# A change to a kernel

A Trainium2 kernel in raw Bass. Each change is traced through the code before it is run; then its result is given, and at the end why.

## The inputs

From the reference program:

~~~python
kernel_name = 'mk_vit_tower_cls_d1_tok_img256_r4_d1f86f'
~~~

The reference program's inputs, by name, type and shape:

~~~text
x: float32 [64, 64, 64, 1]
cls_tok: float32 [1, 1, 64]
L0_tok_p_w: float32 [3, 32]
L0_tok_p_b: float32 [32]
L0_tok_fw1: float32 [4, 32, 32, 12, 12, 2]
L0_tok_fw2: float32 [4, 32, 32, 12, 12, 2]
L0_tok_w_w: float32 [4, 32, 32]
L0_tok_w_b: float32 [4, 32]
L0_tok_bn_g: float32 [4, 32]
L0_tok_bn_b: float32 [4, 32]
L0_tok_q_w: float32 [32, 1]
L0_tok_q_b: float32 [1]
L0_attn_kln_weight: float32 [8, 1, 8]
L0_attn_kln_bias: float32 [8, 1, 8]
L0_attn_vln_weight: float32 [8, 1, 8]
L0_attn_vln_bias: float32 [8, 1, 8]
L0_ffn_router_w: float32 [8, 64]
L0_ffn_w1: float32 [8, 64, 64]
L0_ffn_b1: float32 [8, 64]
L0_ffn_w2: float32 [8, 64, 64]
L0_ffn_b2: float32 [8, 64]
~~~

## The kernel

This version passes the check below. Parts that the changes do not touch are left out, as marked.

~~~python
import numpy as np
import concourse.bass as bass
from concourse import mybir
from contextlib import ExitStack
BATCH, SIDE, CHANNELS, LAYERS = 64, 64, 32, 4
KX_HALF, KY = 12, 12
KX = 2 * KX_HALF
POSITIONS = SIDE * SIDE
QUAD = 4
QUADS = BATCH // QUAD
PAIRS = QUADS // 2
FEATURE_ROWS = 3
BN_EPS = 1e-5
HEADS, HEAD_DIM = 8, 8
DIM = HEADS * HEAD_DIM
EXPERTS = 8
TOKENS = SIDE + 1
LN_EPS = 1e-5
SLOTS = BATCH // 2 + 1
# ... lines 20 to 49 left out
def shape_tables():
# ... lines 51 to 55 left out
    ident = np.eye(128, dtype=np.float32)
# ... lines 57 to 59 left out
    heads = (head[:, None] == head[None, :]).astype(np.float32) / np.float32(TOKENS)
    heads = np.concatenate([heads, heads])
# ... lines 62 to 65 left out
def tower_kernel(nc, images, p_rows, p_cols, mode_w, conv_w, layer_cols, q_cols, cls_tok, head_rows,
# ... lines 67 to 70 left out
    AX = mybir.AxisListType
    raw_d = nc.dram_tensor("raw_maps", [LAYERS, QUADS, 128, POSITIONS], fp32, kind="Internal").ap()
    mixed_d = nc.dram_tensor("mixed_modes", [2 * KX, KY // 2, CHANNELS, 2 * BATCH], fp32, kind="Internal").ap()
    half_d = nc.dram_tensor("half_inverse", [KY * 2, 4, 16, BATCH * CHANNELS], fp32, kind="Internal").ap()
    tok_d = nc.dram_tensor("token_maps", [BATCH, 8, 512], fp32, kind="Internal").ap()
    ctx = ExitStack()
    with ctx:
        def sem(name):
# ... lines 79 to 92 stand in the diff
        at_part = take(2 * 48 * CHANNELS)
        at_w = take(2 * KX * 64)
        at_w2 = take(KX * 64)
        at_img = take(POSITIONS)
        at_half = take(2 * 2048)
        vin = [view(at_in + s * POSITIONS, POSITIONS) for s in range(2)]
        vmap = [view(at_map + s * POSITIONS, POSITIONS) for s in range(2)]
        modes = view(at_modes, KX * KY * BATCH).rearrange("p (y x b) -> p y x b", y=KY, x=KX)
        part = [view(at_part + s * 48 * CHANNELS, 48 * CHANNELS).rearrange("p (k c) -> p k c", c=CHANNELS)
# ... lines 102 to 120 left out
        ident, average, image_of = masks[:, 0:128], masks[:, 128:256], masks[:, 256:288]
        head_mask, falling = masks[:, 288:352], masks[:, 352:360]
# ... lines 123 to 136 left out
        qbias = view(take(1), 1)
        eps_col = view(take(1), 1)
        hrow = [view(at_map + s * 1024, 1024) for s in range(2)]
        tables_in = sem("tables_in")
        zeroed = sem("zeroed")
        grids_in = sem("grids_in")
        layer_in = sem("layer_in")
        t_ready = sem("t_ready")
        t_prod = sem("t_prod")
        e_copied = sems("e_copied")
        ld = [sems("ld_a"), sems("ld_b")]
        relu_done = sem("relu_done")
        transposed = sem("transposed")
        dft_full = sem("dft_full")
        part_a, part_v = sem("part_a"), sem("part_v")
        xs_full = sem("xs_full")
        modes_a, modes_v = sem("modes_a"), sem("modes_v")
        w_in = sems("w_in", 4)
        signed = sem("signed")
# ... lines 156 to 167 left out
        bn_v, bn_p, bn_s = sem("bn_v"), sem("bn_p"), sem("bn_s")
        bn_ready = sem("bn_ready")
        vchain = sem("vchain")
        proj_full, proj_ev, proj_st = sems("proj_full"), sems("proj_ev"), sems("proj_st")
        passed = sem("passed")
        from_one = [dft_full, xs_full, modes_a, modes_v, *out_ev, *stat_done, *map_st, *proj_ev, *proj_st]
        def past(n):
            return n + 1
        at_tail = at_small - 4 * SLOTS - 3 * SLOTS * HEADS
# ... lines 177 to 205 stand in the diff
        ln_sum, ln_root = sem("ln_sum"), sem("ln_root")
        n1_ready, kv_ready = sem("n1_ready"), sem("kv_ready")
# ... lines 208 to 223 stand in the diff
        def wait_full(eng, k):
# ... lines 225 to 352 stand in the diff
                    begin(k)
                    for c in range(0, n, 512):
                        w = min(512, n - c)
                        last = nc.tensor.matmul(ps[:, bank(k) + c // 512, 0:w], pick[0:24, 128 * p:128 * p + 128],
                                                combt[0:24, at + c:at + c + w], start=True, stop=True)
# ... lines 358 to 427 stand in the diff
            fall = falling.unsqueeze(1).broadcast_to([128, SLOTS, EXPERTS])
            logits = ps[:, bank(J_LOG), 0:SLOTS * EXPERTS]
            link(nc.vector.reduce_max(s1, e3(logits), AX.X))
            nc.vector.tensor_tensor(e3(g1), e3(logits), wide(s1), ALU.subtract).then_inc(job_ev[J_LOG % 2], 1)
            wait_evacuated(dve, J_LOG)
            dve.wait_ge(exp_out, 1)
            link(nc.vector.reduce_sum(s1, e3(g2), AX.X))
# ... lines 435 to 442 stand in the diff
            link(nc.vector.tensor_tensor(first, key, wide(s2), ALU.is_equal))
            link(nc.vector.scalar_tensor_tensor(out=other, in0=first, scalar=-2.0, in1=e3(g1), op0=ALU.mult,
                                                op1=ALU.add))
            link(nc.vector.reduce_max(s3, other, AX.X))
            link(nc.vector.tensor_tensor(flag, other, wide(s3), ALU.is_equal))
            link(nc.vector.tensor_tensor(key, flag, fall, ALU.mult))
            link(nc.vector.reduce_max(s2, key, AX.X))
# ... lines 450 to 454 left out
            link(nc.vector.reciprocal(s2, s4))
            link(nc.vector.tensor_tensor(flag, key, wide(s2), ALU.mult))
            def three(value, rest, half, outs):
                link(nc.vector.tensor_copy(half, value))
                link(nc.vector.tensor_copy(outs[0], half))
                link(nc.vector.tensor_tensor(rest, value, half, ALU.subtract))
                link(nc.vector.tensor_copy(half, rest))
# ... lines 462 to 470 stand in the diff
                    wait_full(dve, k)
# ... lines 472 to 481 stand in the diff
        def raw_half(l, q, h):
            if isinstance(l, int) and isinstance(q, int):
                return raw_d[l, q, :, 2048 * h:2048 * h + 2048]
            return raw_d[bass.ds(l, 1), bass.ds(q, 1), :, 2048 * h:2048 * h + 2048].rearrange("a b p n -> (a b p) n")
        def half(tile, h):
            return tile[:, 2048 * h:2048 * h + 2048]
        def y_step(l, q):
# ... lines 489 to 500 left out
        def _(sp):
            for s in from_one:
                sp.sem_inc(s, 1)
            for dst, src in ((img[0:BATCH, :], images), (fy.rearrange("p h n -> p (h n)"), fy_d), (fx, fx_d),
                             (ix[0:96, :], ix_d), (iy[0:96, :], iy_d), (masks, masks_d), (qcols, q_cols),
                             (pcol[0:32, :], p_cols), (p0, p_rows[0:1, :].broadcast_to([128, 32]))):
                sp.dma_start(dst, src).then_inc(tables_in, 16)
            sp.wait_ge(zeroed, 4)
            sp.dma_start(img[BATCH:BATCH + FEATURE_ROWS, :], grids_d).then_inc(grids_in, 16)
            sp.dma_start(prow[BATCH:BATCH + FEATURE_ROWS, :], p_rows[1:4, :]).then_inc(grids_in, 16)
            def layer_tables(l):
                for j in range(QUAD):
                    src = conv_w[l] if isinstance(l, int) else \
                        conv_w[bass.ds(l, 1), :, :].rearrange("a c o -> (a c) o")
                    sp.dma_start(wbd[32 * j:32 * j + 32, 32 * j:32 * j + 32], src).then_inc(layer_in, 16)
                src = layer_cols[l] if isinstance(l, int) else \
                    layer_cols[bass.ds(l, 1), :, :].rearrange("a p n -> (a p) n")
                sp.dma_start(lcols, src).then_inc(layer_in, 16)
            def weights(l, ky):
                src = mode_w[l, ky] if isinstance(l, int) else \
# ... lines 521 to 523 left out
            def mix(l):
# ... lines 525 to 540 left out
                sp.wait_ge(dft_full, past(2 * y_step(l, QUADS)))
                apart(sp)
                weights(l, 3)
                for p in range(KY // 2):
# ... lines 545 to 547 left out
                    for m in range(2):
                        for ri in range(2):
                            k = ri * KX + m * KX_HALF
                            sp.dma_start(mixed_d[k:k + KX_HALF, p, :, :].rearrange("k o n -> o k n"),
                                         view(at_map + POSITIONS + p % 2 * 1536, 1536)
                                         [64 * m + 32 * ri:64 * m + 32 * ri + 32]
                                         .rearrange("o (k n) -> o k n", n=2 * BATCH)).then_inc(mix_st[p % 2], 16)
# ... lines 555 to 564 left out
            def g_load(q, s):
                for x in range(4):
                    src = half_d[:, x, :, bass.ds(q * 128, 128)]
                    sp.dma_start(gtile[s][24 * x:24 * x + 24], src).then_inc(g_in[s], 16)
            def input_load(l, q, s, h):
                sp.dma_start(half(vin[s], h), raw_half(l - 1, q, h)).then_inc(ld[s][h], 16)
            def output_pass(l, first):
# ... lines 572 to 578 left out
                def steps(it, more):
                    for s in range(2):
                        q = 2 * it + s
                        for h in range(2):
                            if more:
                                sp.wait_ge(out_full[h], QUADS * l + q + 1)
# ... lines 585 to 590 left out
                            sp.wait_ge(out_ev[h], past(QUADS * l + q + 1))
# ... lines 592 to 595 left out
            def spectrum_pass(l):
                for s in range(2):
                    sp.wait_ge(map_st[s], past(32 * PAIRS * l))
# ... lines 599 to 608 left out
                sp.wait_ge(transposed, y_step(l, QUADS - 2) + 1)
# ... lines 610 to 612 left out
                sp.wait_ge(transposed, y_step(l, QUADS - 1) + 1)
# ... lines 614 to 620 left out
                spectrum_pass(l)
                layer_tables(l)
                mix(l)
                output_pass(l, False)
            for s in range(2):
                sp.wait_ge(map_st[s], past(32 * PAIRS * LAYERS))
# ... lines 627 to 646 stand in the diff
            def part_evac(l, q, s, c):
                for h in range(2):
                    act.wait_ge(dft_full, past(2 * c + h + 1))
                    if h == 0 and not isinstance(c, int):
                        act.wait_ge(xs_full, past(x_step(l, q) - 1))
                    for ri in range(2):
                        src = ps[0:64, 2 * h:2 * h + 2, 0:384].rearrange("p b (c n) -> p n b c", c=4)
# ... lines 654 to 657 left out
            def modes_evac(q, s, c):
                act.wait_ge(xs_full, past(c + 1))
                for j in range(2):
                    for ri in range(2):
                        src = ps[32 * j:32 * j + 32, 4 + 2 * s:6 + 2 * s, 0:288]\
                            .rearrange("p h (y r x) -> p h y r x", y=6, r=2)[:, :, :, ri, :]
                        dst = modes[32 * ri:32 * ri + 32, :, :, bass.ds(QUAD * q + j, 1)]\
# ... lines 665 to 688 left out
            def map_evac(l, it, s, h):
                act.wait_ge(out_full[h], QUADS * l + 2 * it + s + 1)
                if h == 0:
                    act.wait_ge(map_st[s], past(32 * (PAIRS * l + it)))
                    act.wait_ge(stat_done[s], past(PAIRS * l + it))
                nc.scalar.copy(half(vmap[s], h).rearrange("p (b n) -> p b n", b=4), ps[:, 4 * h:4 * h + 4, :])\
                    .then_inc(out_ev[h], 1)
            def norm_root(l):
                act.wait_ge(bn_p, 2 * l + 2)
                nc.scalar.activation(tiny[:, 3:4], ps[:, 1, 0:1], ACT.Sqrt, bias=eps_col).then_inc(bn_s, 1)
            act.wait_ge(zeroed, 5)
            part_evac(0, 0, 0, 0)
            act.wait_ge(xs_full, past(1))
            nc.scalar.copy(spect[:, 0:288], ps[:, 4, 0:288]).then_inc(modes_a, 1)
# ... lines 703 to 711 left out
            with act.Fori(1, LAYERS) as l:
                act.wait_ge(bn_ready, l)
# ... lines 714 to 740 left out
                        if not last or n < 4:
                            relu(2 * l - 1, it + n // 4, n % 4 // 2, n % 2)
                with act.Fori(0, PAIRS - 1) as it:
                    output(l, it, False)
                output(l, PAIRS - 1, True)
                norm_root(l)
# ... lines 747 to 758 stand in the diff
            def y_transform(l, q, s, c):
                pe.wait_ge(transposed, c + 1)
                blocks = vmap[s].rearrange("p (h d m) -> p h d m", h=2, d=16)
                for h in range(2):
                    if not isinstance(c, int):
                        pe.wait_ge(part_a, 2 * c + h - 1)
# ... lines 765 to 770 left out
            def x_transform(l, q, s, c, x):
                pe.wait_ge(part_a, 2 * c + 2)
                pe.wait_ge(part_v, 2 * c + 2)
                if not isinstance(x, int):
                    pe.wait_ge(modes_a, past(x - 1))
                    pe.wait_ge(modes_v, past(x - 1))
# ... lines 777 to 781 left out
            def mix(l):
                pe.wait_ge(modes_a, past(x_step(l, QUADS)))
                pe.wait_ge(modes_v, past(x_step(l, QUADS)))
                for what, n in MIX_ORDER:
# ... lines 786 to 797 left out
                    else:
                        pe.wait_ge(kx_in[n % 2], 32 * (RING // 2 * l + n // 2 + 1))
                        rows = kxin[n % 2][0:96].rearrange("k (o e b) -> k e b o", e=2, b=BATCH)
# ... lines 801 to 807 left out
            def map_out(l, it, s, stationary, source, ready):
                for h in range(2):
                    ready(h)
                    pe.wait_ge(out_ev[h], past(QUADS * l + 2 * it + s))
# ... lines 812 to 819 left out
                    if h == 0:
                        pe.wait_ge(g_in[s], 64 * (PAIRS * l + it + 1))
# ... lines 822 to 826 left out
            def norm_sums(l):
                for h in range(2):
                    pe.wait_ge(out_ev[h], past(QUADS * (l + 1)))
# ... lines 830 to 842 left out
            pe.wait_ge(modes_a, past(1))
            pe.wait_ge(modes_v, past(1))
            with pe.Fori(0, PAIRS) as it:
                for s in range(2):
                    pe.wait_ge(e_copied[s], it + 1)
                    pe.wait_ge(modes_a, past(2 * it + s))
# ... lines 849 to 892 left out
        def _(dve):
            links = [0]
            def link(ins):
                links[0] += 1
                ins.then_inc(vchain, 1)
                dve.wait_ge(vchain, links[0])
            def part_evac(l, q, s, c):
                for h in range(2):
# ... lines 901 to 903 left out
                    for ri in range(2):
                        src = ps[64:128, 2 * h:2 * h + 2, 0:384].rearrange("p b (c n) -> p n b c", c=4)
# ... lines 906 to 909 left out
            def modes_evac(q, s, c):
                dve.wait_ge(xs_full, past(c + 1))
                for j in range(2, 4):
                    for ri in range(2):
                        src = ps[32 * j:32 * j + 32, 4 + 2 * s:6 + 2 * s, 0:288]\
                            .rearrange("p h (y r x) -> p h y r x", y=6, r=2)[:, :, :, ri, :]
                        dst = modes[32 * ri:32 * ri + 32, :, :, bass.ds(QUAD * q + j, 1)]\
# ... lines 917 to 1064 left out
def laid_out(x, cls_tok, L0_tok_p_w, L0_tok_p_b, L0_tok_fw1, L0_tok_fw2, L0_tok_w_w, L0_tok_w_b, L0_tok_bn_g,
# ... lines 1066 to 1073 left out
    cols = np.stack([a(L0_tok_w_b), a(L0_tok_bn_g), a(L0_tok_bn_b)], axis=2)
# ... lines 1075 to 1101 left out
~~~

## The check

Each version is built for the chip and then run in the instruction-level simulator with its race detector on. The run must end, and the outputs must be finite and agree with the reference within bounds. A version can fail by a data race, a semaphore race, a deadlock, NaN or inf, wrong values, a read of memory that it has not written, or a refusal by the build. The simulator fills memory that was never written with NaN and refuses most reads of bytes that still belong to an earlier tile.

## Change 1, to the kernel above

~~~diff
--- before.py
+++ after.py
@@ -79,14 +79,21 @@
             return ctx.enter_context(nc.semaphore(name))
         def sems(name, n=2):
             return [sem(f"{name}{i}") for i in range(n)]
-        arena = ctx.enter_context(nc.sbuf_tensor("arena", [128, 53000], fp32))
+        with nc.sbuf_tensor("inputs", [128, 2 * POSITIONS], fp32) as inputs:
+            pass
+        PARTS_R = SLOTS * 128 + 2 * 512 + 2 * EXPERTS
+        parts_r = ctx.enter_context(nc.sbuf_tensor("parts_r", [128, PARTS_R], mybir.dt.float32r))
+        ctx.enter_context(nc.sbuf_tensor("rest_of_inputs", [128, 2 * POSITIONS - PARTS_R], fp32))
+        arena = ctx.enter_context(nc.sbuf_tensor("arena", [128, 53000 - 2 * POSITIONS], fp32))
         ps = ctx.enter_context(nc.psum_tensor("ps", [128, 8, 512], fp32))
         top = [0]
         def take(n):
             top[0] += n
             return top[0] - n
         def view(at, n):
-            return arena[:, at:at + n]
+            if at + n <= 2 * POSITIONS:
+                return inputs[:, at:at + n]
+            return arena[:, at - 2 * POSITIONS:at - 2 * POSITIONS + n]
         at_in = take(2 * POSITIONS)
         at_map = take(2 * POSITIONS)
         at_modes = take(KX * KY * BATCH)
@@ -177,29 +184,40 @@
         COLS = SLOTS * DIM
         MAPS = (BATCH // 2) * DIM
         TCOLS = SLOTS * 128
-        top[0] = 0
         tok = lambda n=COLS: view(take(n), n)
         as_slots = lambda t: t.rearrange("p (s d) -> p s d", d=DIM)
         as_heads = lambda t: t.rearrange("p (g d) -> p g d", d=HEAD_DIM)
-        h0, n1, dev, sq, kk, vk, hsum, h1, n2 = (tok() for _ in range(9))
+        bf16, fp32r = mybir.dt.bfloat16, mybir.dt.float32r
+        top[0] = at_map + 2048
+        h0, n1, dev, sq, kk, vk, hsum = (tok() for _ in range(7))
         n1t = view(take(TCOLS), TCOLS)
-        kvm = view(take(4096), 4096)
-        hid = [view(take(TCOLS), TCOLS) for _ in range(EXPERTS // 2)]
-        clsrow = hid[0][:, 0:4096]
+        hid = [n1t] + [view(take(TCOLS), TCOLS) for _ in range(EXPERTS // 2 - 1)]
         hrows = view(take(256), 256)
         router = view(take(EXPERTS), EXPERTS)
         w1 = view(take(512), 512)
         w2 = view(take(256), 256).rearrange("p (e d) -> p e d", d=DIM)
         b1 = view(take(4), 4)
         b2 = view(take(DIM), DIM)
-        clso = view(take(DIM), DIM)
-        bf16 = mybir.dt.bfloat16
         combt = view(take(TCOLS // 2), TCOLS // 2).bitcast(bf16)
         picks = view(take(512), 512)
         pick = view(take(256), 256).bitcast(bf16)
         b2p = [view(take(DIM // 2), DIM // 2).bitcast(bf16) for _ in range(3)]
         assert top[0] <= at_tail
-        comb3 = kk[:, 1320:2112].rearrange("p (s e) -> p s e", e=24)
+        h1, n2 = kk, vk
+        at_kk = at_map + 2048 + 4 * COLS
+        outt = view(at_kk, 2048 + 128)
+        top[0] = 0
+        def take_r(n):
+            at = take(n)
+            return parts_r[:, at:at + n]
+        n2r = take_r(TCOLS)
+        w1h, w1l, rth, rtl = take_r(512), take_r(512), take_r(EXPERTS), take_r(EXPERTS)
+        assert top[0] == PARTS_R
+        kvm = hid[1][:, 0:4096]
+        kvc = view(take(DIM), DIM)
+        clst = view(take(DIM), DIM)
+        assert top[0] <= at_map
+        comb3 = h0[:, 1320:2112].rearrange("p (s e) -> p s e", e=24)
         s1, s2, s3, s4 = (view(at_tail + SLOTS * i, SLOTS) for i in range(4))
         g1, g2, g3 = (view(at_tail + 4 * SLOTS + SLOTS * HEADS * i, SLOTS * HEADS) for i in range(3))
         tok_in = sem("tok_in")
@@ -208,16 +226,21 @@
         n2_ready = sem("n2_ready")
         job_full = sems("job_full")
         job_ev = sems("job_ev")
-        cls_in = sem("cls_in")
+        tok_st = sem("tok_st")
+        n2_high = sem("n2_high")
+        parted = sem("parted")
         exp_out = sem("exp_out")
         split_ready = sem("split_ready")
         out_ready = sem("out_ready")
         stored = sem("stored")
-        (J_N1T, J_N1T2, J_N1C, J_KV, J_KV2, J_CLS, J_CLS2, J_ATT, J_N2T, J_N2T2, J_N2C, J_LOG) = range(12)
-        J_UP = 12
-        J_CT = J_UP + 12
-        J_BC = J_CT + 3
+        (J_N1T, J_N1T2, J_N1C, J_KVC, J_KV, J_KV2, J_ATT, J_ATT2, J_CLS, J_CLST, J_N2T, J_N2T2, J_N2C, J_LOG,
+         J_UP) = range(15)
+        J_CT = J_UP + 9
+        J_BC = J_CT + 6
         J_OUT = J_BC + 12
+        def up_job(p, i):
+            return J_UP + 3 * p + i + (3 if p == 3 else 0)
+        QUARTER = BATCH // 8
         PARTS = ((0, 2048), (2048, 2048), (4096, 128))
         def bank(k):
             return 4 * (k % 2)
@@ -225,128 +248,166 @@
             eng.wait_ge(job_full[k % 2], k // 2 + 1)
         def wait_evacuated(eng, k):
             eng.wait_ge(job_ev[k % 2], k // 2 + 1)
-        def sync_tokens(sp):
-            for s in range(2):
-                sp.wait_ge(proj_st[s], past(64 * PAIRS))
-            sp.dma_start(as_slots(h0)[:, 0:BATCH // 2, :],
-                         tok_d.rearrange("(s e) r (u y) -> (e r u) s y", e=2, y=DIM)).then_inc(tok_in, 16)
+        def sync_constants(sp):
             sp.dma_start(as_slots(h0)[:, BATCH // 2, :], cls_tok.broadcast_to([128, DIM])).then_inc(tok_in, 16)
             sp.dma_start(hrows.rearrange("p (a d) -> p a d", a=4),
                          head_rows.unsqueeze(0).broadcast_to([128, 4, DIM])).then_inc(tok_in, 16)
-            sp.dma_start(router[0:64], router_t).then_inc(tok_in, 16)
-            sp.dma_start(w1[0:64].rearrange("p (e f) -> p e f", e=EXPERTS), w1_t).then_inc(tok_in, 16)
+            for i in range(2):
+                rows = slice(64 * i, 64 * i + 64)
+                sp.dma_start(router[rows], router_t).then_inc(tok_in, 16)
+                sp.dma_start(w1[rows].rearrange("p (e f) -> p e f", e=EXPERTS), w1_t).then_inc(tok_in, 16)
             sp.dma_start(w2, w2_rows).then_inc(tok_in, 16)
             sp.dma_start(b1, b1_cols).then_inc(tok_in, 16)
             sp.dma_start(picks[0:24], picks_d).then_inc(tok_in, 16)
             for i in range(3):
                 sp.dma_start(b2[8 * i:8 * i + 8], b2_rows).then_inc(tok_in, 16)
-            wait_evacuated(sp, J_CLS)
-            wait_evacuated(sp, J_CLS2)
-            for e in range(2):
-                sp.dma_start(clso[e:BATCH:2], clsrow[0:1, 2048 * e:2048 * e + 2048]
-                             .rearrange("a (b d) -> a b d", d=DIM)).then_inc(cls_in, 16)
-            sp.wait_ge(out_ready, 2)
+        def quarter_load(sp, c):
+            for s in range(2):
+                sp.wait_ge(proj_st[s], past(64 * 2 * (c + 1)))
+            sp.dma_start(as_slots(h0)[:, QUARTER * c:QUARTER * c + QUARTER, :],
+                         tok_d[16 * c:16 * c + 16].rearrange("(s e) r (u y) -> (e r u) s y", e=2, y=DIM))\
+              .then_inc(tok_st, 16)
+        def sync_tokens(sp):
             o = as_slots(dev)
-            for e in range(2):
-                sp.dma_start(out[e:BATCH:2, 1:TOKENS, :].rearrange("s t d -> t s d"),
-                             o[64 * e:64 * e + 64, 0:BATCH // 2, :]).then_inc(stored, 16)
+            for i in range(2):
+                sp.wait_ge(out_ready, i + 1)
+                for e in range(2):
+                    sp.dma_start(out[32 * i + e:32 * i + 32:2, 1:TOKENS, :].rearrange("s t d -> t s d"),
+                                 o[64 * e:64 * e + 64, 16 * i:16 * i + 16, :]).then_inc(stored, 16)
+            sp.wait_ge(out_ready, 3)
             sp.dma_start(out[:, 0, :], o[0:BATCH, BATCH // 2, :]).then_inc(stored, 16)
-            sp.wait_ge(stored, 48)
+            sp.wait_ge(stored, 80)
+        def spans(a, n):
+            return slice(a, a + n), slice(HEADS * a, HEADS * (a + n))
+        def first_roots(act, a, n, which):
+            step = 2 * (0 if a == BATCH // 2 else 1 + a // QUARTER) + which + 1
+            sl, hd = spans(a, n)
+            act.wait_ge(ln_sum, step)
+            if which == 0:
+                nc.scalar.activation(s3[:, sl], s2[:, sl], ACT.Sqrt, bias=eps_col, scale=1.0 / DIM)\
+                    .then_inc(ln_root, 1)
+            else:
+                nc.scalar.activation(g3[:, hd], g2[:, hd], ACT.Sqrt, bias=0.0, scale=1.0 / (HEAD_DIM - 1))\
+                    .then_inc(ln_root, 1)
         def scalar_tokens(act):
-            def root(k, dst, src, scale, bias):
-                act.wait_ge(ln_sum, k)
-                nc.scalar.activation(dst, src, ACT.Sqrt, bias=bias, scale=scale).then_inc(ln_root, 1)
             def evac(k, dst, rows, width):
                 wait_full(act, k)
                 src = ps[0:rows, bank(k):bank(k) + 4, :].rearrange("p b n -> p (b n)")[:, 0:width]
-                nc.scalar.copy(dst, src).then_inc(job_ev[k % 2], 1)
-            root(1, s3, s2, 1.0 / DIM, eps_col)
+                return nc.scalar.copy(dst, src)
+            def last_root(i, a, n):
+                act.wait_ge(ln_sum, 11 + i)
+                nc.scalar.activation(s3[:, a:a + n], s2[:, a:a + n], ACT.Sqrt, bias=eps_col, scale=1.0 / DIM)\
+                    .then_inc(ln_root, 1)
             for k, (at, n) in zip((J_N1T, J_N1T2, J_N1C), PARTS):
-                evac(k, n1t[0:64, at:at + n], 64, n)
-            root(2, g3, g2, 1.0 / (HEAD_DIM - 1), 0.0)
-            for k, at in ((J_CLS, 0), (J_CLS2, 2048)):
-                evac(k, clsrow[0:1, at:at + 2048], 1, 2048)
-            root(3, s3, s2, 1.0 / DIM, eps_col)
+                evac(k, n1t[0:64, at:at + n], 64, n).then_inc(job_ev[k % 2], 1)
+            last_root(0, 0, 16)
+            evac(J_CLS, clst[0:64], 64, BATCH).then_inc(job_ev[J_CLS % 2], 1)
+            last_root(1, 16, 17)
             for k, (at, n) in zip((J_N2T, J_N2T2, J_N2C), PARTS):
-                evac(k, n1t[0:64, at:at + n], 64, n)
+                evac(k, n2r[:, at:at + n], 128, n).then_inc(n2_high, 1)
             wait_evacuated(act, J_LOG)
             nc.scalar.activation(g2, g1, ACT.Exp).then_inc(exp_out, 1)
-            for p in range(EXPERTS // 2):
+            def gelu(p):
                 for i, (at, n) in enumerate(PARTS):
-                    k = J_UP + 3 * p + i
+                    k = up_job(p, i)
                     wait_full(act, k)
                     src = ps[:, bank(k):bank(k) + 4, :].rearrange("p b n -> p (b n)")[:, 0:n]
                     nc.scalar.activation(hid[p][:, at:at + n], src, ACT.Gelu, bias=b1[:, p:p + 1])\
                         .then_inc(job_ev[k % 2], 1)
+            for p in range(EXPERTS // 2 - 1):
+                gelu(p)
             for i, (at, n) in enumerate(PARTS):
-                evac(J_CT + i, combt[0:24, at:at + n], 24, n)
+                evac(J_CT + i, combt[0:24, at:at + n], 24, n).then_inc(job_ev[(J_CT + i) % 2], 1)
+            gelu(EXPERTS // 2 - 1)
+            evac(J_OUT, outt[:, 0:2048], 128, 2048).then_inc(job_ev[J_OUT % 2], 1)
+            evac(J_OUT + 1, outt[0:64, 2048:2176], 64, 128).then_inc(job_ev[(J_OUT + 1) % 2], 1)
         def tensor_tokens(pe):
             def begin(k):
                 pe.wait_ge(job_ev[k % 2], k // 2)
             def cols(k, rows, width):
                 return ps[rows, bank(k):bank(k) + 4, :].rearrange("p b n -> p (b n)")[:, 0:width]
-            def turn(k, tiles, source, rows=slice(0, 64)):
+            def turn(k, tiles, source, rows):
                 begin(k)
                 for i, t in enumerate(tiles):
                     last = nc.tensor.transpose(cols(k, rows, 2048)[:, 128 * i:128 * i + 128], source[:, t, :],
                                                ident)
                 last.then_inc(job_full[k % 2], 1)
             groups = (range(0, 16), range(16, 32), range(32, 33))
+            low, high = slice(0, 64), slice(64, 128)
             for s in range(2):
                 pe.wait_ge(proj_ev[s], past(PAIRS))
             pe.wait_ge(tok_in, 16 * 11)
-            pe.wait_ge(n1_ready, 1)
+            pe.wait_ge(n1_ready, 5)
             for k, tiles in zip((J_N1T, J_N1T2, J_N1C), groups):
-                turn(k, tiles, as_slots(n1))
-            pe.wait_ge(kv_ready, 1)
+                turn(k, tiles, as_slots(n1), low)
+            pe.wait_ge(kv_ready, 5)
             k3, v3 = as_slots(kk), as_slots(vk)
+            begin(J_KVC)
+            nc.tensor.matmul(cols(J_KVC, low, 64), k3[low, BATCH // 2, :], v3[low, BATCH // 2, :], start=True,
+                             stop=True).then_inc(job_full[J_KVC % 2], 1)
             for e, k in ((0, J_KV), (1, J_KV2)):
                 begin(k)
                 rows = slice(64 * e, 64 * e + 64)
                 for t in range(BATCH // 2):
-                    dst = cols(k, slice(0, 64), 2048)[:, 64 * t:64 * t + 64]
-                    nc.tensor.matmul(dst, k3[rows, t, :], v3[rows, t, :], start=True, stop=False)
-                    last = nc.tensor.matmul(dst, k3[rows, BATCH // 2, :], v3[rows, BATCH // 2, :],
-                                            start=False, stop=True)
+                    last = nc.tensor.matmul(cols(k, low, 2048)[:, 64 * t:64 * t + 64], k3[rows, t, :],
+                                            v3[rows, t, :], start=True, stop=True)
                 last.then_inc(job_full[k % 2], 1)
+            wait_evacuated(pe, J_KV)
             wait_evacuated(pe, J_KV2)
-            for k, at in ((J_CLS, 0), (J_CLS2, 2048)):
+            for k, tiles in ((J_ATT, groups[0]), (J_ATT2, groups[1])):
                 begin(k)
-                for c in range(4):
-                    last = nc.tensor.matmul(ps[0:1, bank(k) + c, :], n1t[0:64, 4096:4097],
-                                            kvm[0:64, at + 512 * c:at + 512 * c + 512], start=True, stop=True)
+                for i, t in enumerate(tiles):
+                    for e in range(2):
+                        last = nc.tensor.matmul(cols(k, slice(64 * e, 64 * e + 64), 2048)[:, 64 * i:64 * i + 64],
+                                                n1t[0:64, 128 * t + 64 * e:128 * t + 64 * e + 64],
+                                                kvm[0:64, 2048 * e + 64 * t:2048 * e + 64 * t + 64],
+                                                start=True, stop=True)
                 last.then_inc(job_full[k % 2], 1)
-            begin(J_ATT)
+            begin(J_CLS)
             for b in range(BATCH):
-                t, e = b // 2, b % 2
-                last = nc.tensor.matmul(cols(J_ATT, slice(64 * e, 64 * e + 64), 2048)[:, 64 * t:64 * t + 64],
-                                        n1t[0:64, 128 * t + 64 * e:128 * t + 64 * e + 64],
-                                        kvm[0:64, 2048 * e + 64 * t:2048 * e + 64 * t + 64], start=True, stop=True)
-            last.then_inc(job_full[J_ATT % 2], 1)
-            pe.wait_ge(n2_ready, 1)
-            for k, tiles in zip((J_N2T, J_N2T2, J_N2C), groups):
-                turn(k, tiles, as_slots(n2))
+                at = 2048 * (b % 2) + 64 * (b // 2)
+                last = nc.tensor.matmul(cols(J_CLS, low, 64)[:, b:b + 1], kvm[0:64, at:at + 64],
+                                        n1t[0:64, 4096:4097], start=True, stop=True)
+            last.then_inc(job_full[J_CLS % 2], 1)
+            wait_evacuated(pe, J_CLS)
+            begin(J_CLST)
+            nc.tensor.transpose(cols(J_CLST, low, 64), clst[0:64], ident[0:64, 0:64])\
+                .then_inc(job_full[J_CLST % 2], 1)
+            for i, (k, tiles) in enumerate(zip((J_N2T, J_N2T2, J_N2C), groups)):
+                pe.wait_ge(n2_ready, min(i, 1) + 1)
+                begin(k)
+                for j, t in enumerate(tiles):
+                    for rows in (low, high):
+                        last = nc.tensor.matmul(cols(k, rows, 2048)[:, 128 * j:128 * j + 128], as_slots(n2)[:, t, :],
+                                                ident, start=True, stop=True)
+                last.then_inc(job_full[k % 2], 1)
             wait_evacuated(pe, J_N2C)
             wait_evacuated(pe, J_N2T2)
+            pe.wait_ge(parted, 4)
             begin(J_LOG)
             for t in range(SLOTS):
-                last = nc.tensor.matmul(cols(J_LOG, slice(0, 128), 264)[:, 8 * t:8 * t + 8],
-                                        n1t[0:64, 128 * t:128 * t + 128], router[0:64, :], start=True, stop=True)
+                for i, part in enumerate((rth, rtl)):
+                    last = nc.tensor.matmul(cols(J_LOG, slice(0, 128), 264)[:, 8 * t:8 * t + 8],
+                                            n2r[:, 128 * t:128 * t + 128], part, start=(i == 0), stop=(i == 1))
             last.then_inc(job_full[J_LOG % 2], 1)
-            for p in range(EXPERTS // 2):
+            def up(p):
                 for i, (at, n) in enumerate(PARTS):
-                    k = J_UP + 3 * p + i
+                    k = up_job(p, i)
                     begin(k)
-                    for c in range(0, n, 512):
-                        w = min(512, n - c)
-                        last = nc.tensor.matmul(ps[:, bank(k) + c // 512, 0:w], w1[0:64, 128 * p:128 * p + 128],
-                                                n1t[0:64, at + c:at + c + w], start=True, stop=True)
+                    for j, part in enumerate((w1h, w1l)):
+                        for c in range(0, n, 512):
+                            w = min(512, n - c)
+                            last = nc.tensor.matmul(ps[:, bank(k) + c // 512, 0:w], part[:, 128 * p:128 * p + 128],
+                                                    n2r[:, at + c:at + c + w], start=(j == 0), stop=(j == 1))
                     last.then_inc(job_full[k % 2], 1)
+            for p in range(EXPERTS // 2 - 1):
+                up(p)
             pe.wait_ge(split_ready, 1)
             for i, tiles in enumerate(groups):
-                turn(J_CT + i, tiles, comb3, rows=slice(0, 24))
-            wait_evacuated(pe, J_CT + 1)
-            wait_evacuated(pe, J_CT + 2)
+                turn(J_CT + i, tiles, comb3, slice(0, 24))
+            up(EXPERTS // 2 - 1)
+            for i in range(3):
+                wait_evacuated(pe, J_CT + i)
             for p in range(EXPERTS // 2):
                 for i, (at, n) in enumerate(PARTS):
                     k = J_BC + 3 * p + i
@@ -358,70 +419,120 @@
                     last.then_inc(job_full[k % 2], 1)
             wait_evacuated(pe, J_BC + 11)
             wait_evacuated(pe, J_BC + 10)
-            for k, tiles in ((J_OUT, range(32)), (J_OUT + 1, range(32, 33))):
+            for k, width, parts in ((J_OUT, 512, PARTS[0:2]), (J_OUT + 1, 128, PARTS[2:3])):
                 begin(k)
-                for i, t in enumerate(tiles):
-                    dst = cols(k, slice(0, 128), 2048)[:, 64 * i:64 * i + 64]
-                    for p in range(EXPERTS // 2):
-                        nc.tensor.matmul(dst, hid[p][:, 128 * t:128 * t + 128], w2[:, p, :], start=(p == 0),
-                                         stop=False)
-                    for i3 in range(3):
-                        last = nc.tensor.matmul(dst, combt[0:24, 128 * t:128 * t + 128], b2p[i3][0:24, :],
-                                                start=False, stop=(i3 == 2))
+                steps = [(w2[:, p, :], hid[p][:]) for p in range(EXPERTS // 2)]
+                steps += [(b2p[i3][0:24, :], combt[0:24]) for i3 in range(3)]
+                for j, (weights, tokens) in enumerate(steps):
+                    for c in range(parts[0][1] // width):
+                        for i, (at, n) in enumerate(parts):
+                            last = nc.tensor.matmul(ps[64 * i:64 * i + 64, bank(k) + c, 0:width], weights,
+                                                    tokens[:, at + width * c:at + width * c + width],
+                                                    start=(j == 0), stop=(j == len(steps) - 1))
                 last.then_inc(job_full[k % 2], 1)
+            begin(J_OUT + 2)
+            for c in range(16):
+                last = nc.tensor.transpose(cols(J_OUT + 2, slice(0, 128), 2048)[:, 128 * c:128 * c + 128],
+                                           outt[:, 128 * c:128 * c + 128], ident)
+            last.then_inc(job_full[(J_OUT + 2) % 2], 1)
+            begin(J_OUT + 3)
+            nc.tensor.transpose(cols(J_OUT + 3, slice(0, 128), 64), outt[0:64, 2048:2176], ident[0:64, 0:64])\
+                .then_inc(job_full[(J_OUT + 3) % 2], 1)
+        def vector_first_norms(dve, link, a, n, k):
+            sl, hd = spans(a, n)
+            at = slice(DIM * a, DIM * (a + n))
+            x3, d3, q3 = (as_slots(t)[:, sl, :] for t in (h0, dev, sq))
+            wide = lambda t: t[:, sl].unsqueeze(2).broadcast_to([128, n, DIM])
+            link(nc.vector.reduce_sum(s1[:, sl], x3, AX.X))
+            link(nc.vector.tensor_scalar(s4[:, sl], s1[:, sl], 1.0 / DIM, None, ALU.mult))
+            link(nc.vector.tensor_tensor(d3, x3, wide(s4), ALU.subtract))
+            link(nc.vector.tensor_tensor(sq[:, at], dev[:, at], dev[:, at], ALU.mult))
+            nc.vector.reduce_sum(s2[:, sl], q3, AX.X).then_inc(ln_sum, 1)
+            dve.wait_ge(ln_root, k)
+            link(nc.vector.reciprocal(s4[:, sl], s3[:, sl]))
+            link(nc.vector.tensor_tensor(as_slots(n1)[:, sl, :], d3, wide(s4), ALU.mult))
+            nc.vector.tensor_tensor(hsum[:, at], h0[:, at], n1[:, at], ALU.add).then_inc(n1_ready, 1)
+            n3, d3, q3 = (as_heads(t)[:, hd, :] for t in (n1, dev, sq))
+            wide = lambda t: t[:, hd].unsqueeze(2).broadcast_to([128, n * HEADS, HEAD_DIM])
+            link(nc.vector.reduce_sum(g1[:, hd], n3, AX.X))
+            link(nc.vector.tensor_scalar(g2[:, hd], g1[:, hd], 1.0 / HEAD_DIM, None, ALU.mult))
+            link(nc.vector.tensor_tensor(d3, n3, wide(g2), ALU.subtract))
+            link(nc.vector.tensor_tensor(sq[:, at], dev[:, at], dev[:, at], ALU.mult))
+            nc.vector.reduce_sum(g2[:, hd], q3, AX.X).then_inc(ln_sum, 1)
+            dve.wait_ge(ln_root, k + 1)
+            link(nc.vector.tensor_scalar(g1[:, hd], g3[:, hd], LN_EPS, None, ALU.add))
+            link(nc.vector.reciprocal(g2[:, hd], g1[:, hd]))
+            link(nc.vector.tensor_tensor(q3, d3, wide(g2), ALU.mult))
+            row = lambda i: hrows[:, 64 * i:64 * i + 64].unsqueeze(1).broadcast_to([128, n, DIM])
+            k3, v3, q3 = (as_slots(t)[:, sl, :] for t in (kk, vk, sq))
+            link(nc.vector.tensor_tensor(k3, q3, row(0), ALU.mult))
+            nc.vector.tensor_tensor(v3, q3, row(2), ALU.mult)
+            link(nc.vector.tensor_tensor(k3, k3, row(1), ALU.add))
+            last = nc.vector.tensor_tensor(v3, v3, row(3), ALU.add)
+            if a == BATCH // 2:
+                link(last)
+                last = nc.vector.tensor_scalar(vk[:, MAPS:COLS], vk[:, MAPS:COLS], 1.0 / 64, None, ALU.mult)
+            last.then_inc(kv_ready, 1)
         def vector_chain(dve, links):
             def link(ins):
                 links[0] += 1
                 ins.then_inc(vchain, 1)
                 dve.wait_ge(vchain, links[0])
-            def layer_norm(src, dst, k):
-                x3, d3 = as_slots(src), as_slots(dev)
-                wide = lambda t: t.unsqueeze(2).broadcast_to([128, SLOTS, DIM])
-                link(nc.vector.reduce_sum(s1, x3, AX.X))
-                link(nc.vector.tensor_scalar(s4, s1, 1.0 / DIM, None, ALU.mult))
-                link(nc.vector.tensor_tensor(d3, x3, wide(s4), ALU.subtract))
-                link(nc.vector.tensor_tensor(sq, dev, dev, ALU.mult))
-                nc.vector.reduce_sum(s2, as_slots(sq), AX.X).then_inc(ln_sum, 1)
-                dve.wait_ge(ln_root, k)
-                link(nc.vector.reciprocal(s4, s3))
-                link(nc.vector.tensor_tensor(as_slots(dst), d3, wide(s4), ALU.mult))
             dve.wait_ge(tok_in, 16 * 11)
-            layer_norm(h0, n1, 1)
-            nc.vector.tensor_tensor(hsum, h0, n1, ALU.add).then_inc(n1_ready, 1)
-            n3, d3 = as_heads(n1), as_heads(dev)
-            wide = lambda t: t.unsqueeze(2).broadcast_to([128, SLOTS * HEADS, HEAD_DIM])
-            link(nc.vector.reduce_sum(g1, n3, AX.X))
-            link(nc.vector.tensor_scalar(g2, g1, 1.0 / HEAD_DIM, None, ALU.mult))
-            link(nc.vector.tensor_tensor(d3, n3, wide(g2), ALU.subtract))
-            link(nc.vector.tensor_tensor(sq, dev, dev, ALU.mult))
-            nc.vector.reduce_sum(g2, as_heads(sq), AX.X).then_inc(ln_sum, 1)
-            dve.wait_ge(ln_root, 2)
-            link(nc.vector.tensor_scalar(g1, g3, LN_EPS, None, ALU.add))
-            link(nc.vector.reciprocal(g2, g1))
-            link(nc.vector.tensor_tensor(as_heads(sq), d3, wide(g2), ALU.mult))
-            row = lambda i: hrows[:, 64 * i:64 * i + 64].unsqueeze(1).broadcast_to([128, SLOTS, DIM])
-            link(nc.vector.tensor_tensor(as_slots(kk), as_slots(sq), row(0), ALU.mult))
-            link(nc.vector.tensor_tensor(as_slots(kk), as_slots(kk), row(1), ALU.add))
-            link(nc.vector.tensor_tensor(as_slots(vk), as_slots(sq), row(2), ALU.mult))
-            link(nc.vector.tensor_tensor(as_slots(vk), as_slots(vk), row(3), ALU.add))
-            nc.vector.tensor_scalar(vk[:, MAPS:COLS], vk[:, MAPS:COLS], 1.0 / 64, None, ALU.mult)\
-                .then_inc(kv_ready, 1)
+            vector_first_norms(dve, link, BATCH // 2, 1, 1)
+            for c in range(4):
+                dve.wait_ge(tok_st, 16 * (c + 1))
+                vector_first_norms(dve, link, QUARTER * c, QUARTER, 3 + 2 * c)
+            for s in range(2):
+                dve.wait_ge(proj_full[s], PAIRS)
+                dve.wait_ge(proj_st[s], past(64 * PAIRS))
+            for whole, high, low in ((w1, w1h, w1l), (router, rth, rtl)):
+                nc.vector.tensor_copy(high, whole).then_inc(parted, 1)
+                dve.wait_ge(parted, 1 if whole is w1 else 3)
+                nc.vector.tensor_tensor(low, whole, high.bitcast(fp32), ALU.subtract).then_inc(parted, 1)
+            heads = lambda n: head_mask[0:64].unsqueeze(1).broadcast_to([64, n, DIM])
+            wait_full(dve, J_KVC)
+            link(nc.vector.tensor_tensor(kvc[0:64], ps[0:64, bank(J_KVC), 0:64], head_mask[0:64], ALU.mult))
+            dve.sem_inc(job_ev[J_KVC % 2], 1)
             for k, at in ((J_KV, 0), (J_KV2, 2048)):
                 wait_full(dve, k)
                 src = ps[0:64, bank(k):bank(k) + 4, :].rearrange("p b (i d) -> p (b i) d", d=DIM)
-                nc.vector.tensor_tensor(kvm[0:64, at:at + 2048].rearrange("p (i d) -> p i d", d=DIM), src,
-                                        head_mask[0:64].unsqueeze(1).broadcast_to([64, 32, DIM]), ALU.mult)\
+                dst = kvm[0:64, at:at + 2048].rearrange("p (i d) -> p i d", d=DIM)
+                link(nc.vector.tensor_tensor(dst, src, heads(32), ALU.mult))
+                nc.vector.tensor_tensor(dst, dst, kvc[0:64].unsqueeze(1).broadcast_to([64, 32, DIM]), ALU.add)\
                     .then_inc(job_ev[k % 2], 1)
-            wait_full(dve, J_ATT)
+            def last_norm(i, a, n):
+                x3, d3, q3 = (as_slots(t)[:, a:a + n, :] for t in (h1, dev, sq))
+                at = slice(DIM * a, DIM * (a + n))
+                wide = lambda t: t[:, a:a + n].unsqueeze(2).broadcast_to([128, n, DIM])
+                link(nc.vector.reduce_sum(s1[:, a:a + n], x3, AX.X))
+                link(nc.vector.tensor_scalar(s4[:, a:a + n], s1[:, a:a + n], 1.0 / DIM, None, ALU.mult))
+                link(nc.vector.tensor_tensor(d3, x3, wide(s4), ALU.subtract))
+                link(nc.vector.tensor_tensor(sq[:, at], dev[:, at], dev[:, at], ALU.mult))
+                nc.vector.reduce_sum(s2[:, a:a + n], q3, AX.X).then_inc(ln_sum, 1)
+                dve.wait_ge(ln_root, 11 + i)
+                link(nc.vector.reciprocal(s4[:, a:a + n], s3[:, a:a + n]))
+                nc.vector.tensor_tensor(as_slots(n2)[:, a:a + n, :], d3, wide(s4), ALU.mult).then_inc(n2_ready, 1)
+            def attended(k, at):
+                wait_full(dve, k)
+                nc.vector.tensor_tensor(h1[:, at:at + 1024], ps[:, bank(k):bank(k) + 2, :]
+                                        .rearrange("p b n -> p (b n)"), hsum[:, at:at + 1024], ALU.add)\
+                    .then_inc(job_ev[k % 2], 1)
+                wait_evacuated(dve, k)
+            attended(J_ATT, 0)
+            last_norm(0, 0, 16)
+            attended(J_ATT2, 1024)
             link(nc.vector.tensor_copy(h1[:, MAPS:COLS], hsum[:, MAPS:COLS]))
-            nc.vector.tensor_tensor(h1[:, 0:MAPS], ps[:, bank(J_ATT):bank(J_ATT) + 4, :]
-                                    .rearrange("p b n -> p (b n)"), hsum[:, 0:MAPS], ALU.add)\
-                .then_inc(job_ev[J_ATT % 2], 1)
-            wait_evacuated(dve, J_ATT)
-            dve.wait_ge(cls_in, 32)
-            link(nc.vector.tensor_tensor(h1[0:BATCH, MAPS:COLS], hsum[0:BATCH, MAPS:COLS], clso[0:BATCH], ALU.add))
-            layer_norm(h1, n2, 3)
-            nc.vector.tensor_tensor(hsum, h1, n2, ALU.add).then_inc(n2_ready, 1)
+            wait_full(dve, J_CLST)
+            nc.vector.tensor_tensor(h1[0:BATCH, MAPS:COLS], hsum[0:BATCH, MAPS:COLS], ps[0:64, bank(J_CLST), 0:64],
+                                    ALU.add).then_inc(job_ev[J_CLST % 2], 1)
+            wait_evacuated(dve, J_CLST)
+            last_norm(1, 16, 17)
+            for i, (k, (at, n)) in enumerate(zip((J_N2T, J_N2T2, J_N2C), PARTS)):
+                dve.wait_ge(n2_high, i + 1)
+                src = ps[64:128, bank(k):bank(k) + 4, :].rearrange("p b n -> p (b n)")[:, 0:n]
+                nc.vector.tensor_tensor(n2r[64:128, at:at + n], src, n2r[64:128, at:at + n].bitcast(fp32),
+                                        ALU.subtract).then_inc(job_ev[k % 2], 1)
             wait_full(dve, J_LOG)
             e3 = lambda t: t.rearrange("p (s e) -> p s e", e=EXPERTS)
             wide = lambda t: t.unsqueeze(2).broadcast_to([128, SLOTS, EXPERTS])
@@ -435,8 +546,8 @@
             link(nc.vector.reciprocal(s2, s1))
             link(nc.vector.tensor_tensor(e3(g1), e3(g2), wide(s2), ALU.mult))
             link(nc.vector.reduce_max(s1, e3(g1), AX.X))
-            first, other, key = e3(kk[:, 0:264]), e3(kk[:, 264:528]), e3(kk[:, 528:792])
-            second, flag = e3(kk[:, 792:1056]), e3(kk[:, 1056:1320])
+            first, other, key = e3(h0[:, 0:264]), e3(h0[:, 264:528]), e3(h0[:, 528:792])
+            second, flag = e3(h0[:, 792:1056]), e3(h0[:, 1056:1320])
             link(nc.vector.tensor_tensor(flag, e3(g1), wide(s1), ALU.is_equal))
             link(nc.vector.tensor_tensor(key, flag, fall, ALU.mult))
             link(nc.vector.reduce_max(s2, key, AX.X))
@@ -462,9 +573,10 @@
                 link(nc.vector.tensor_copy(outs[1], half))
                 link(nc.vector.tensor_tensor(rest, rest, half, ALU.subtract))
                 link(nc.vector.tensor_copy(outs[2], rest))
-            three(flag, key, e3(vk[:, 0:132].bitcast(bf16)), [comb3[:, :, 8 * i:8 * i + 8] for i in range(3)])
-            three(b2[0:24], vk[0:24, 132:196], vk[0:24, 196:228].bitcast(bf16), [t[0:24] for t in b2p])
+            three(flag, key, e3(n1[:, 0:132].bitcast(bf16)), [comb3[:, :, 8 * i:8 * i + 8] for i in range(3)])
+            three(b2[0:24], n1[0:24, 132:196], n1[0:24, 196:228].bitcast(bf16), [t[0:24] for t in b2p])
             nc.vector.tensor_copy(pick[0:24], picks[0:24]).then_inc(split_ready, 1)
+            nc.vector.tensor_tensor(hsum, h1, n2, ALU.add).then_inc(n2_ready, 1)
             for p in range(EXPERTS // 2):
                 for i, (at, n) in enumerate(PARTS):
                     k = J_BC + 3 * p + i
@@ -472,10 +584,16 @@
                     src = ps[:, bank(k):bank(k) + 4, :].rearrange("p b n -> p (b n)")[:, 0:n]
                     nc.vector.tensor_tensor(hid[p][:, at:at + n], hid[p][:, at:at + n], src, ALU.mult)\
                         .then_inc(job_ev[k % 2], 1)
-            for k, (at, n) in ((J_OUT, (0, MAPS)), (J_OUT + 1, (MAPS, DIM))):
-                wait_full(dve, k)
-                src = ps[:, bank(k):bank(k) + 4, :].rearrange("p b n -> p (b n)")[:, 0:n]
-                nc.vector.tensor_tensor(dev[:, at:at + n], src, hsum[:, at:at + n], ALU.add).then_inc(out_ready, 1)
+            dve.wait_ge(n2_ready, 3)
+            wait_full(dve, J_OUT + 2)
+            turned = ps[:, bank(J_OUT + 2):bank(J_OUT + 2) + 4, :].rearrange("p b (t h d) -> p h (b t) d", h=2, d=DIM)
+            for i in range(2):
+                here = slice(1024 * i, 1024 * i + 1024)
+                nc.vector.tensor_tensor(as_slots(dev[:, here]), turned[:, i], as_slots(hsum[:, here]), ALU.add)\
+                    .then_inc(out_ready, 1)
+            wait_full(dve, J_OUT + 3)
+            nc.vector.tensor_tensor(dev[:, MAPS:COLS], ps[:, bank(J_OUT + 3), 0:64], hsum[:, MAPS:COLS], ALU.add)\
+                .then_inc(out_ready, 1)
         block = ctx.enter_context(nc.Block())
         def apart(eng):
             eng.sem_inc(passed, 1)
@@ -627,20 +745,22 @@
             for s in range(2):
                 for h in range(2):
                     input_load(LAYERS, s, s, h)
-            def project(it, more):
-                for s in range(2):
-                    if more:
-                        sp.wait_ge(proj_full[s], it + 1)
-                        for h in range(2):
-                            input_load(LAYERS, 2 * it + s + 2, s, h)
-                    sp.wait_ge(proj_ev[s], past(it + 1))
-                    for c in range(4):
-                        dst = tok_d[bass.ds((2 * it + s) * QUAD, QUAD), c:c + 5:4, :]
-                        sp.dma_start(dst, hrow[s][32 * c:32 * c + QUAD].rearrange("j (r n) -> j r n", r=2))\
-                          .then_inc(proj_st[s], 16)
-            with sp.Fori(0, PAIRS - 1) as it:
-                project(it, True)
-            project(PAIRS - 1, False)
+            sp.wait_ge(bn_ready, LAYERS)
+            sync_constants(sp)
+            for q in range(QUADS):
+                s, it = q % 2, q // 2
+                if q + 2 < QUADS:
+                    sp.wait_ge(proj_full[s], it + 1)
+                    for h in range(2):
+                        input_load(LAYERS, q + 2, s, h)
+                sp.wait_ge(proj_ev[s], past(it + 1))
+                for c in range(4):
+                    dst = tok_d[QUAD * q:QUAD * q + QUAD, c:c + 5:4, :]
+                    sp.dma_start(dst, hrow[s][32 * c:32 * c + QUAD].rearrange("j (r n) -> j r n", r=2))\
+                      .then_inc(proj_st[s], 16)
+                if q % 4 == 0 and q:
+                    quarter_load(sp, q // 4 - 1)
+            quarter_load(sp, 3)
             sync_tokens(sp)
         @block.scalar
         def _(act):
@@ -747,12 +867,19 @@
             act.wait_ge(bn_v, 3 * LAYERS + 2)
             for s in range(2):
                 act.wait_ge(map_st[s], past(32 * PAIRS * LAYERS))
-            with act.Fori(0, PAIRS) as it:
-                for s in range(2):
-                    act.wait_ge(proj_full[s], it + 1)
-                    act.wait_ge(proj_st[s], past(64 * it))
-                    nc.scalar.activation(hrow[s].rearrange("p (r n) -> p r n", r=2), ps[:, 2 * s:2 * s + 2, :],
-                                         ACT.Identity, bias=qbias).then_inc(proj_ev[s], 1)
+            for q in range(QUADS):
+                s, it = q % 2, q // 2
+                act.wait_ge(proj_full[s], it + 1)
+                act.wait_ge(proj_st[s], past(64 * it))
+                nc.scalar.activation(hrow[s].rearrange("p (r n) -> p r n", r=2), ps[:, 2 * s:2 * s + 2, :],
+                                     ACT.Identity, bias=qbias).then_inc(proj_ev[s], 1)
+                if q == 1:
+                    first_roots(act, BATCH // 2, 1, 0)
+                    first_roots(act, BATCH // 2, 1, 1)
+                if q >= 4 and q % 2:
+                    first_roots(act, QUARTER * (q // 4 - 1), QUARTER, q // 2 % 2)
+            for k in range(2):
+                first_roots(act, QUARTER * 3, QUARTER, k)
             scalar_tokens(act)
         @block.tensor
         def _(pe):
~~~

### Trace

1. The hunks in order.
- `arena` is cut to 53000 - 8192 columns. `inputs` is opened and closed, and `parts_r` (fp32r, 5264 columns) plus a filler take its place. `view` picks a tensor by offset.
- The tail layout moves to `at_map + 2048`. `n2r`, `w1h`, `w1l`, `rth`, `rtl`, `kvc` and `clst` lie in the old input area. `kvm` aliases `hid[1]`, and `h1`/`n2` alias `kk`/`vk`.
- Semaphores `tok_st`, `n2_high` and `parted` replace `cls_in`. Jobs are renumbered.
- `sync_constants`, `quarter_load` and `sync_tokens` replace one token load. `router` and `w1` are loaded twice.
- ScalarE: `first_roots` in the projection loop, new evacuations. TensorE: KVC, split attention, CLST, fp32r products, turned output. VectorE: quarter norms, splits, new evacuations.
- The SP and ScalarE projection loops are unrolled.

2. Space and assertions. PARTS_R = 4224 + 1024 + 16 = 5264; `kvc` and `clst` end at 5392, below `at_map` = 8192. The upper layout is 2048 + 14784 (seven COLS) + 4224 + 12672 + 256 + 8 + 512 + 256 + 4 + 64 + 2112 + 512 + 256 + 96 = 37804, so it ends at 45996. The old layout ended at 48364 and met the same `assert top[0] <= at_tail`. No view straddles 8192. The total allocation is unchanged.

3. Job numbers. N1T 0 to 2, KVC 3, KV 4, 5, ATT 6, 7, CLS 8, CLST 9, N2 10 to 12, LOG 13, UP 14 to 22, CT 23 to 25, the last UP 26 to 28, BC 29 to 40, OUT 41 to 44. `up_job(3, i)` = 14 + 9 + i + 3 = 26 + i, which agrees. `begin(10)` needs `job_ev[0]` = 5 (jobs 0, 2, 4, 6, 8). `begin(44)` needs 22, from jobs 0 to 42. Every job from 0 to 42 has one evacuation increment; N2 jobs get theirs from VectorE after `n2_high`. The counts close.

4. Can the quarter loads share `tok_st` safely? The Trainium skill's DMA page warns that two DMAs in flight on one semaphore can fill each other's wait. Load 0 is issued at q=4 and load 1 at q=8. Load 1 needs `proj_ev` of q=8. ScalarE reaches q=8 only after `first_roots` at q=5, which waits `ln_sum` 3, which VectorE posts only after `tok_st` 16. Load 2 (q=12) stands likewise behind q=9's root. Load 3 needs q=15's `proj_ev`, behind q=13's root (`ln_sum` 7, after `tok_st` 48). Only one is in flight at a time, so this closes.

5. Does the projection loop deadlock? At q=1 ScalarE waits `ln_sum` 1 and 2, from VectorE's class-slot norm, which needs `tok_in` and, between the two, ScalarE's own `ln_root` 1. SP issues those loads before the q loop, after `bn_ready` reaches LAYERS. Where the last `bn_ready` increment stands is left out. At q=5, `quarter_load(0)` was already issued at SP's q=4 and needs only stores of q=0 to 3. No cycle in the printed lines.

6. Is `tok_in` counted rightly? The increments in `sync_constants` are: `cls_tok` 1, `hrows` 1, then per half `router` 1 and `w1` 1, so 4, `w2` 1, `b1` 1, `picks` 1, `b2` 3. That is 1 + 1 + 4 + 1 + 1 + 1 + 3 = 12 DMAs, a final value of 192. The old list was h0 maps, cls, hrows, router, w1, w2, b1, picks and three b2: 11, a final value of 176. The h0 map load moved to `tok_st` (-1) and two copies were added (+2).
The waits remain `pe.wait_ge(tok_in, 16 * 11)` and `dve.wait_ge(tok_in, 16 * 11)`, that is 176.

7. Does anything else order the twelfth? The SP queue issues all twelve with no wait between them. The DMA page of the Trainium skill says completion is not FIFO per issuing engine, and that a count short of the full one does not tell which bytes have landed. So 176 can be met by many sets of increments, and any load may be the missing part. VectorE goes straight to `vector_first_norms(dve, link, BATCH // 2, 1, 1)`, reading the `cls_tok` slot and then `hrows`, and later `w1`, `router`, `picks` and `b2`. No later wait names `tok_in` at 192. The `proj_st` waits count other DMAs, and the `proj_full` and `proj_ev` waits count no DMA. The fault is real.

8. The remaining places.
- `parted`: high 1, low 2, high 3, low 4, each copy waited before its subtraction. `w1h` lies in the `vin[1]` area, and `dve.wait_ge(proj_full[s], PAIRS)` comes before the write. Closed.
- `n2r` is written by ScalarE as fp32r for all 128 rows; VectorE rewrites rows 64 to 127 after `n2_high`, and TensorE waits for the evacuations plus `parted` 4. Closed.
- `kvm` on `hid[1]`: GELU p=1 comes after J_LOG, which follows CLS. Closed.
- `outt` covers `kk` and 64 columns of `vk`. The sum of `h1` and `n2` into `hsum` precedes VectorE's BC evacuations, which TensorE awaits before J_OUT. Closed.
- J_OUT writes column tiles 0 and 64 of the same banks; groups in different quadrants are independent under the PSUM page. `turned` gives tile 16h + c, which fits `as_slots`.
- fp32r operands on both sides of J_LOG and UP were written as fp32r tiles. No illegal operand is visible.

9. Weighing. No capacity, job-count or deadlock fault shows in the printed lines. The certain fault is the threshold of 176 against twelve increments of 16. It is met at VectorE's first tail wait, before any of the later arithmetic. The wait can be satisfied by differing sets of DMA increments, with one increment left unordered against it. The forecast is a semaphore race. A data race on the loaded constants is the second candidate, should the detector follow only the bytes.

Verdict before the run: it fails with a semaphore race (chance of passing: 4 in 100).

### Result

The version failed with a semaphore race.

~~~text
SemaphoreRace: DVE (I-5017) waits for semaphore $161 tok_in >= 176, which can be met by SP (I-819) (incremented it to 16), SP (I-820) (incremented it to 32), SP (I-821) (incremented it to 48), SP (I-822) (incremented it to 64), SP (I-823) (incremented it to 80), SP (I-824) (incremented it to 96), SP (I-825) (incremented it to 112), SP (I-826) (incremented it to 128), SP (I-827) (incremented it to 144), SP (I-828) (incremented it to 160), SP (I-829) (incremented it to 176) and also by SP (I-820) (incremented it to 32), SP (I-821) (incremented it to 48), SP (I-822) (incremented it to 64), SP (I-823) (incremented it to 80), SP (I-824) (incremented it to 96), SP (I-825) (incremented it to 112), SP (I-826) (incremented it to 128), SP (I-827) (incremented it to 144), SP (I-828) (incremented it to 160), SP (I-829) (incremented it to 176), SP (I-830) (incremented it to 192): on hardware the wait
~~~

## Trying a fix

Steps 6 and 7 found it: the message's twelve SP increments, I-819 to I-830, are the loads of `sync_constants`, reaching 192, while DVE I-5017 waits for 176. A repair can make the wait count all twelve increments. TensorE's printed wait on `tok_in` has the same stale 11. The message is cut after "on hardware the wait".

~~~diff
--- before.py
+++ after.py
@@ -337,5 +337,5 @@
             for s in range(2):
                 pe.wait_ge(proj_ev[s], past(PAIRS))
-            pe.wait_ge(tok_in, 16 * 11)
+            pe.wait_ge(tok_in, 16 * 12)
             pe.wait_ge(n1_ready, 5)
             for k, tiles in zip((J_N1T, J_N1T2, J_N1C), groups):
@@ -479,5 +479,5 @@
                 ins.then_inc(vchain, 1)
                 dve.wait_ge(vchain, links[0])
-            dve.wait_ge(tok_in, 16 * 11)
+            dve.wait_ge(tok_in, 16 * 12)
             vector_first_norms(dve, link, BATCH // 2, 1, 1)
             for c in range(4):
~~~

Both waits then need all twelve increments of 16, so only one set can meet 192, and no constant is read before it lands. SP issues all twelve before its projection loop, so no new cycle arises, and space is unchanged. The remaining risk is a second fault that the first hid: early tail writes over areas whose last readers are left out, or the fp32r products. The printed job counts close, which favours a pass. Chance of passing: 73 in 100.

The patched version passed the check.

The pass confirms that a wait for the full 192 closes the reported race and that no second fault shows in the simulator; the patched version was not run on a chip. The patch cures the fault and gives up no part of the change. TensorE's hunk was not tested alone: its later wait on `n1_ready` already follows VectorE's wait. No other printed wait names `tok_in`.

## Why change 1 failed

The message shows two sets of increments that can meet the wait, and the Trainium skill's DMA page gives the reason: completion is not FIFO per issuing engine, and only the full count shows that all data has landed. Before the change, the waits stood at the full count, which only one set of loads could meet.

A run on a chip could read stale data: the page reports stale reads when DMAs in flight share a semaphore. That run was not made for this kernel.

The trace in hindsight. Step 6 decided it, and step 7 gave the reason; both hold.

Step 5 left the last `bn_ready` increment open, as unprinted. The patched version passes with only the two waits changed, so in the simulator that wait ends and the projection loop does not deadlock. The second candidate of step 9, a data race on the loaded constants, comes from the same short wait, and the patched version shows none.

To carry over. When a change moves, adds or duplicates DMAs that increment one semaphore, recount every increment and compare the total with every wait on that semaphore, on each engine. A wait below the full total with all of the DMAs in flight leaves any one of the loads possibly missing. A wait below the total is safe where each increment that it does not count is ordered after the wait, or after the increments that it counts, as step 4 shows for `tok_st`.
